# Sharing the evacuation of the second-half attention output bank between the Scalar and Vector engines in the middle batches

A Trainium2 kernel in raw Bass, reviewed for correctness before it was run.

## The reference

~~~python
import numpy as np
import jax
import jax.numpy as jnp
def _softmax(x, axis=-1):
    return jax.nn.softmax(x, axis=axis)
def _gelu(x):
    return jax.nn.gelu(x, approximate=True)
def _silu(x):
    return jax.nn.silu(x)
def _sigmoid(x):
    return jax.nn.sigmoid(x)
def _layernorm(x, axis=-1, eps=1e-05):
    m = jnp.mean(x, axis=axis, keepdims=True)
    v = jnp.var(x, axis=axis, keepdims=True)
    return (x - m) / jnp.sqrt(v + eps)
def _scatter_add(tgt, idx, src, axis=0):
    return tgt.at[idx].add(src)
def _segment_sum(src, seg, n):
    return jax.ops.segment_sum(src, seg, n)
kernel_name = 'mk_seq_postln_d1_jaxref_r4_2717a1'
def setup_inputs(seed: int=0):
    np.random.seed(seed)
    _w = jnp.asarray
    def _L0_attn_setup():
        import jax, jax.numpy as jnp
        import numpy as np
        HIDDEN = 256
        HEADS = 16
        HEAD_DIM = HIDDEN // HEADS
        ROPE_BASE = 10000.0
        def _rope_cos_sin(seq_len, dim):
            inv_freq = 1.0 / ROPE_BASE ** (jnp.arange(0, dim, 2, dtype=jnp.float32) / dim)
            t = jnp.arange(seq_len, dtype=jnp.float32)
            freqs = jnp.einsum('i,j->ij', t, inv_freq)
            emb = jnp.concatenate([freqs, freqs], axis=-1)
            return (jnp.cos(emb), jnp.sin(emb))
        def _apply_rope(x, cos, sin):
            x1, x2 = (x[..., 0::2], x[..., 1::2])
            c = cos[..., :x1.shape[-1]]
            s = sin[..., :x1.shape[-1]]
            return jnp.concatenate([x1 * c - x2 * s, x1 * s + x2 * c], axis=-1)
        key = jax.random.key(seed)
        ks = jax.random.split(key, 9)
        B, S = (4, 512)
        lim = 1.0 / np.sqrt(HIDDEN)
        def lin(kw, kb):
            W = jax.random.uniform(kw, (HIDDEN, HIDDEN), jnp.float32, -lim, lim)
            b = jax.random.uniform(kb, (HIDDEN,), jnp.float32, -lim, lim)
            return (W, b)
        Wq, bq = lin(ks[0], ks[1])
        Wk, bk = lin(ks[2], ks[3])
        Wv, bv = lin(ks[4], ks[5])
        Wo, bo = lin(ks[6], ks[7])
        x = jax.random.normal(ks[8], (B, S, HIDDEN), jnp.float32)
        return {'x': x, 'Wq': Wq, 'bq': bq, 'Wk': Wk, 'bk': bk, 'Wv': Wv, 'bv': bv, 'Wo': Wo, 'bo': bo}
    _L0_attn_in = _L0_attn_setup()
    def _L0_ffn_setup():
        import jax, jax.numpy as jnp
        import numpy as np
        EPS = 1e-05
        def _quantize(W):
            gamma = jnp.mean(jnp.abs(W))
            return jnp.clip(jnp.round(W / (gamma + EPS)), -1.0, 1.0)
        key = jax.random.key(seed)
        k_x, k_w1, k_b1, k_w2, k_b2 = jax.random.split(key, 5)
        n_embd = 256
        d_ff = 4 * n_embd
        B, S = (4, 1024)
        bound1 = 1.0 / np.sqrt(n_embd)
        bound2 = 1.0 / np.sqrt(d_ff)
        x = jax.random.normal(k_x, (B, S, n_embd), dtype=jnp.float32)
        W1 = jax.random.uniform(k_w1, (d_ff, n_embd), jnp.float32, -bound1, bound1)
        b1 = jax.random.uniform(k_b1, (d_ff,), jnp.float32, -bound1, bound1)
        W2 = jax.random.uniform(k_w2, (n_embd, d_ff), jnp.float32, -bound2, bound2)
        b2 = jax.random.uniform(k_b2, (n_embd,), jnp.float32, -bound2, bound2)
        return {'x': x, 'W1': W1, 'b1': b1, 'W2': W2, 'b2': b2}
    _L0_ffn_in = _L0_ffn_setup()
    _d = {'L0_attn_x': _L0_attn_in['x'], 'L0_attn_Wq': _L0_attn_in['Wq'], 'L0_attn_bq': _L0_attn_in['bq'], 'L0_attn_Wk': _L0_attn_in['Wk'], 'L0_attn_bk': _L0_attn_in['bk'], 'L0_attn_Wv': _L0_attn_in['Wv'], 'L0_attn_bv': _L0_attn_in['bv'], 'L0_attn_Wo': _L0_attn_in['Wo'], 'L0_attn_bo': _L0_attn_in['bo'], 'L0_ffn_W1': _L0_ffn_in['W1'], 'L0_ffn_b1': _L0_ffn_in['b1'], 'L0_ffn_W2': _L0_ffn_in['W2'], 'L0_ffn_b2': _L0_ffn_in['b2']}
    _x0 = _d['L0_attn_x']
    _d['L0_attn_x'] = jax.random.normal(jax.random.fold_in(jax.random.key(seed), 1), (16, 1024, 256), dtype=_x0.dtype)
    del _x0
    return _d
def reference(L0_attn_x, L0_attn_Wq, L0_attn_bq, L0_attn_Wk, L0_attn_bk, L0_attn_Wv, L0_attn_bv, L0_attn_Wo, L0_attn_bo, L0_ffn_W1, L0_ffn_b1, L0_ffn_W2, L0_ffn_b2):
    def _L0_attn_ref(x, Wq, bq, Wk, bk, Wv, bv, Wo, bo):
        import jax, jax.numpy as jnp
        import numpy as np
        HIDDEN = 256
        HEADS = 16
        HEAD_DIM = HIDDEN // HEADS
        ROPE_BASE = 10000.0
        def _rope_cos_sin(seq_len, dim):
            inv_freq = 1.0 / ROPE_BASE ** (jnp.arange(0, dim, 2, dtype=jnp.float32) / dim)
            t = jnp.arange(seq_len, dtype=jnp.float32)
            freqs = jnp.einsum('i,j->ij', t, inv_freq)
            emb = jnp.concatenate([freqs, freqs], axis=-1)
            return (jnp.cos(emb), jnp.sin(emb))
        def _apply_rope(x, cos, sin):
            x1, x2 = (x[..., 0::2], x[..., 1::2])
            c = cos[..., :x1.shape[-1]]
            s = sin[..., :x1.shape[-1]]
            return jnp.concatenate([x1 * c - x2 * s, x1 * s + x2 * c], axis=-1)
        B, S, _ = x.shape
        scale = HEAD_DIM ** (-0.5)
        def proj(W, b):
            y = jnp.einsum('bsd,ed->bse', x, W) + b
            return y.reshape(B, S, HEADS, HEAD_DIM).transpose(0, 2, 1, 3)
        q = proj(Wq, bq)
        k = proj(Wk, bk)
        v = proj(Wv, bv)
        cos, sin = _rope_cos_sin(S, HEAD_DIM)
        cos = cos[None, None]
        sin = sin[None, None]
        q = _apply_rope(q, cos, sin) * scale
        k = _apply_rope(k, cos, sin)
        attn = jnp.einsum('bhsd,bhtd->bhst', q, k)
        attn = jax.nn.softmax(attn, axis=-1)
        out = jnp.einsum('bhst,bhtd->bhsd', attn, v)
        out = out.transpose(0, 2, 1, 3).reshape(B, S, HIDDEN)
        return jnp.einsum('bsd,ed->bse', out, Wo) + bo
    def _L0_ffn_ref(x, W1, b1, W2, b2):
        import jax, jax.numpy as jnp
        import numpy as np
        EPS = 1e-05
        def _quantize(W):
            gamma = jnp.mean(jnp.abs(W))
            return jnp.clip(jnp.round(W / (gamma + EPS)), -1.0, 1.0)
        Wq1 = _quantize(W1)
        Wq2 = _quantize(W2)
        h = jax.nn.relu(jnp.einsum('bsd,fd->bsf', x, Wq1) + b1)
        out = jnp.einsum('bsf,df->bsd', h, Wq2) + b2
        return out
    x = L0_attn_x
    x = _layernorm(x + _L0_attn_ref(x, L0_attn_Wq, L0_attn_bq, L0_attn_Wk, L0_attn_bk, L0_attn_Wv, L0_attn_bv, L0_attn_Wo, L0_attn_bo), axis=-1)
    x = _layernorm(x + _L0_ffn_ref(x, L0_ffn_W1, L0_ffn_b1, L0_ffn_W2, L0_ffn_b2), axis=-1)
    return x
_drawn_inputs = setup_inputs
def setup_inputs(seed=0):
    import zlib
    import numpy as np
    out = dict(_drawn_inputs(seed))
    spreads = {}
    factors = {'L0_attn_Wq': 8.0,
     'L0_attn_bq': 8.0,
     'L0_attn_Wk': 8.0,
     'L0_attn_bk': 8.0,
     'L0_attn_Wv': 4.871,
     'L0_ffn_b1': 21.642,
     'L0_ffn_b2': 64.0,
     'L0_attn_bv': 4.683,
     'L0_attn_bo': 2.807}
    for name, (base, spread) in spreads.items():
        noise = np.random.default_rng([zlib.crc32(name.encode()), seed]).standard_normal(out[name].shape)
        drawn = base * np.exp(spread * noise) if base else spread * noise
        out[name] = jnp.asarray(drawn.astype(out[name].dtype))
    for name, factor in factors.items():
        out[name] = (out[name] * factor).astype(out[name].dtype)
    return out
~~~

## The kernel before

This version passed the check below.

Parts that the change does not touch are left out, as marked.

~~~python
import numpy as np
import concourse.bass as bass
from concourse import mybir
from contextlib import ExitStack
B, S, D = 16, 1024, 256
H, HD = 16, 16
F = 1024
P = 128
G = 4
HG = H // G
TQ = S // G
TL = TQ // P
TT = S // P
KC = D // P
FT = F // P
QH = 2
NQ = S // QH
STEPS = QH * TT
VW = HD + 1
PARTS = 2
TERMS = 3
ROWS = TERMS * HD
MROWS = 2
UPPER = P // 2
RING = 3
SC_BANKS = 2
MS_BANKS = 3
HALF = HG // 2
Q_PARTS = [0, 0, 1]
K_PARTS = [0, 1, 0]
EPS = 1e-5
Q_SCALE = HD ** -0.5
NS1 = HG * TT * 2
OWN_STEPS = 4
HALF_TILES = NS1 // QH
IN_WAIT = 12
TERNARY_PIECES = 4
JOBS_BEHIND = ("e0", "o0", "v0", "t3a", "f0", "f2", "g0", "g2")
PROJ_JOBS = {1: [{2: "e0", 3: "e1", 4: "o0", 5: "o1", 6: "v0", 7: "v1"}],
             2: [{0: "e0", 1: "e1", 2: "o0", 3: "o1", 4: "v0", 5: "v1"}, {8: "e0", 9: "e1", 10: "o0", 11: "o1", 12: "v0", 13: "v1"}]}
TAIL_JOBS = {0: "t3a", 1: "t3b", 6: "t4", 8: "f0", 9: "f1", 10: "f2", 11: "f3", 12: "g0", 13: "g1", 14: "g2", 15: "g3"}
SPLIT_STEP = 14
SECOND_SPLIT_STEP = 5
RECIP_AT = (10, 3)
FIRST_RECIP_AT = (11, 3)
HEADS_SIDE_BY_SIDE = (0, 2, 1, 3)
LOW_STEPS = {61: 0, 62: 1}
FIRST_NORM = {(1, 1): "sum 0", (1, 2): "sum 1", (1, 3): "stats 0", (3, 2): "stats 1", (3, 3): "moments 0"}
SECOND_SUMS = {(15, 1): "sum 0", (15, 2): "sum 1"}
LAST_PERIOD = 11
LAST_JOBS = {0: "t3a", 1: "t3b", 6: "t4", 7: "f0", 8: "f1", 9: "f2", 10: "f3", 13: "g0", 14: "g1", 15: "g2", 16: "g3"}
LAST_FIRST_NORM = {(1, 1): "sum 0", (1, 2): "sum 1", (2, 1): "stats 0", (2, 3): "stats 1", (3, 0): "moments 0"}
LAST_SECOND_NORM = {(16, 1): "sum 0", (16, 2): "sum 1", (17, 1): "stats 0", (17, 3): "stats 1", (18, 0): "moments 0"}
LAST_RECIP_AT = (3, 3)
LAST_LOW_AT = (6, 2)
SECOND_NORM = {(6, 1): "stats 0", (8, 1): "stats 1", (8, 3): "moments 0"}
NORM_BEFORE_LAST = {(0, 1): "stats 0", (0, 3): "stats 1", (2, 0): "moments 0"}
MAXIMA_AT = {(OWN_STEPS, 0): "combine 1", (OWN_STEPS, 1): "turn 1",
# ... lines 59 to 108 left out
FIRST_TILES = in_first_unit()
FIRST_ORDER = [*range(0, HALF_TILES, 2), *range(1, HALF_TILES, 2)]
# ... lines 111 to 126 left out
def build(nc, x, xt, wqk, bqk, wv, bvc, wo, bo, w1, b1, w2, b2, rope, ident, out):
# ... lines 128 to 130 left out
    ALU = mybir.AluOpType
    ACT = mybir.ActivationFunctionType
    AX = mybir.AxisListType
    qk_d = nc.dram_tensor("qk_parts", (B, 2, D, PARTS, S), fp32).ap()
    v_d = nc.dram_tensor("v_ones", (B, G, P, TT * HG * VW), fp32).ap()
    at_d = nc.dram_tensor("attention", (B, G, P, S), fp32).ap()
    rd_d = nc.dram_tensor("reciprocals", (B, G, H, TQ), fp32).ap()
    m_d = nc.dram_tensor("maxima", (B, G, QH, MROWS, HG * S), fp32).ap()
    with ExitStack() as ctx:
        def sb(name, shape, dt=fp32):
            return ctx.enter_context(nc.sbuf_tensor(name, shape, dt))
        def pb(name, shape):
            return ctx.enter_context(nc.psum_tensor(name, shape, fp32))
        def sem(name):
            return ctx.enter_context(nc.semaphore(name))
# ... lines 146 to 207 left out
        wv_raw = os_[:, :, :].rearrange("p i t -> p (i t)")
        sc = [pb(f"sc{i}", [P, NQ]) for i in range(SC_BANKS)]
        ms = [pb(f"ms{i}", [P, 512]) for i in range(MS_BANKS)]
        ob = pb("ob", [P, NQ])
        job = [pb(f"job{i}", [P, 512]) for i in range(2)]
        free_banks = sc + ms
# ... lines 214 to 230 left out
        small = rot[:, 1, 1, :]
        low_den, low_rden, mid_den, mid_rden, high_rden = (small[:, begin:end] for begin, end in ((0, 32), (32, 64), (64, 80), (80, 96), (96, 112)))
        late = cs_sb[:, :, :].rearrange("p i s -> p (i s)").rearrange("p (n t f) -> p n t f", t=TL, f=D)
        x_of = {2: xb, 3: xt_sb}
        y_of = {2: y, 3: late[:, 0]}
        st_of = {2: st, 3: small[:, 112:124].rearrange("p (t f) -> p t f", f=6)}
        mv_of = {2: mv, 3: small[:, 124:128].rearrange("p (t f) -> p t f", f=2)}
        ve_of = {2: ve, 3: small[:, 128:130]}
        rstd_of = {2: rstd, 3: small[:, 130:132]}
        h1_of = {2: h1, 3: late[:, 1]}
        h1b_of = {2: h1b, 3: late[:, 2]}
        h1_t_of = {2: h1_t, 3: [part[:, :, :].rearrange("p c t -> p (c t)") for part in xt_r]}
        hid_of = [hid[0], hid[1], h1_f[:, :].rearrange("p (k t) -> p k t", t=TQ), ao]
        hid_r_of = {2: hid_r, 3: [part[0][:, :, :].rearrange("p h (n t) -> p (h n) t", t=TQ) for part in (qa, ka)]}
        names = """weights_loaded weights_high weights_low xt_high xt_low rope_loaded bias_scaled bias_spread bias_ready bias_folded consts_loaded w1_loaded w2_loaded w1_again w2_again abs_summed sums_ready thresholds_set thr_half signs_done ternary_done
            ones_set halves_done rows_set powers_set xt_loaded v_half even_ready even_taken odd_ready odd_taken v_ready v_taken roped products
            rotated parts_done parts_stored v_stored
            first_rows mx_cleared m_stored m_loaded s1_ready s1_taken max_done mx_turned negated high_done mx_taken
            s2_ready exp_done pv_done o_taken ob_zero
            wo_high wo_low att_scaled att_high o_loaded den_loaded recip_done rd_stored rd_loaded att_done t3_ready t3_taken y_done stats_done moments_done
            var_done rstd_done h1_centred h1_done t4_ready t4_taken split_high split_low f_ready f_even_taken f_odd_taken hid_high hid_low t6_ready t6_taken
            xn_loaded xb_done h1b_done y2_done stats2_done moments2_done var2_done rstd2_done centred res_done out_stored first_high
            h1_high zeros_made more_weights low_den_loaded low_inverted low_kept low_loaded low_done
            mid_den_loaded mid_inverted mid_kept mid_loaded mid_done den_turned den_inverted spread_done high_scaled""".split()
        s = {n: sem(n) for n in names}
        qk_loaded = [sem(f"qk_loaded{i}") for i in range(RING + 1)]
        v_loaded = [sem(f"v_loaded{i}") for i in range(2)]
        first_stored = [sem(f"first_stored{i}") for i in range(G)]
        first_loaded = [sem(f"first_loaded{i}") for i in range(G)]
        at_stored = [sem(f"at_stored{i}") for i in range(QH)]
        def upto(b, g, each, n):
            return b * (G * each) + (g * each + n)
        block = ctx.enter_context(nc.Block())
        QK_DMAS = 2 * 2 * TERMS
# ... lines 265 to 267 left out
            return (b * G + g) % RING
        def loads_of(b, g):
            if b == B - 1 and g >= 2:
                return (1 if g == 2 else (b * G + 2) // RING + 1) * 16 * QK_DMAS
            return ((b * G + g) // RING + 1) * 16 * QK_DMAS
        four_from = (B * G - 1) * HG * STEPS + HG * OWN_STEPS
        three_from = B * G * HG * STEPS - HG * (G * STEPS - min(LOW_STEPS))
        def score_bank(n):
            if n < four_from:
                return sc[n % SC_BANKS]
            return four_banks[n % 4] if n < three_from else three_banks[(n - three_from) % 3]
        def scores_before(n):
            if n < four_from:
                return n + 1 - SC_BANKS
            return 1 + max(m for m in range(n - 5, n) if score_bank(m) is score_bank(n) or m == n - 5)
        def values_of(b, g, qh):
            return (QH * g + qh) % 2 if b == B - 1 else g % 2
        def parts_stored_before(b, g):
            return upto(b, g, 32, 0) - 32 * G
        def operand(ring, b, g, j, rows):
            base = j // HALF * UPPER
            return ring[slot_of(b, g)][base:base + rows, j % HALF, :]
        pairs_of = {"sums 2": ms[0:2], "sums 3": (sc[1], ob), "job": job, "turned": (sc[0], ms[2])}
        first_layer_at = {(2, 0): "sums 2", (2, 1): "sums 3", (2, 2): "job", (2, 3): "sums 2",
                          (3, 0): "sums 3", (3, 1): "job", (3, 2): "sums 2", (3, 3): "sums 3"}
        second_layer_at = {2: "turned", 3: "job"}
        def turned_at(g):
            return [bank[:, (g - 2) * TQ:(g - 1) * TQ] for bank in pairs_of["turned"]]
        def sums_of(g):
            return [bank[:, 0:TQ] for bank in pairs_of[f"sums {g}"]]
        def result_of(b, g):
# ... lines 299 to 342 left out
        def _(sp):
# ... lines 344 to 361 left out
            def first_heads_out(g):
                sp.wait_ge(s["parts_done"], g + 1)
                first_parts_out(g, 0, P // G)
            def first_parts_out(g, begin, end):
                for i in range(2):
                    sp.dma_start(qk_d[0, i].rearrange("(p e) a t -> p e a t", e=2)[begin:end, :, :, g * TQ:(g + 1) * TQ],
                                 first_parts[g][begin:end, i].bitcast(fp32)).then_inc(first_stored[g], 16)
            def proj_out(b, g):
                v_out(b, g)
# ... lines 371 to 374 left out
            def load_qk(b, g):
                if g == 0:
                    sp.wait_ge(s["v_stored"], upto(b, G, 16, 0))
                    sp.wait_ge(s["parts_stored"], parts_stored_before(b, G))
                wait_used(sp, s["s2_ready"], upto(b, g, HG * STEPS, (1 - RING) * HG * STEPS))
                load_rows(b, g, slice(0, S), qk_loaded[slot_of(b, g)])
            def load_v(b, g, qh=0):
                i = values_of(b, g, qh)
                sp.dma_start(v_sb[i][:, :, :, :].rearrange("p t h c -> p (t h c)"), v_d[b, half_at(b, g, qh)[0]]
                             ).then_inc(v_loaded[i], 16)
            def move_maxima(b, g, qh):
                sp.wait_ge(s["mx_taken"], upto(b, g, QH, qh + 1))
                for m in range(MROWS):
                    sp.dma_start(m_d[b, g, qh, m].rearrange("(r q c) -> q r c", q=P // 32, c=32), nm[:, m, :].bitcast(fp32)
                                 ).then_inc(s["m_stored"], 16)
                sp.wait_ge(s["m_stored"], upto(b, g, QH * 32, (qh + 1) * 32))
                unit_, into = half_at(b, g, qh)
                for half in range(2):
                    base = half * UPPER + ROWS
                    sp.dma_start(qa[slot_of(b, unit_)][base:base + MROWS, :, into * NQ:(into + 1) * NQ].bitcast(fp32),
                                 m_d[b, g, qh][:, half * HALF * S:(half + 1) * HALF * S].rearrange("m (h t) -> m h t", t=S)[:, :, qh * NQ:(qh + 1) * NQ]
                                 ).then_inc(s["m_loaded"], 16)
            def store_attention(b, g, qh):
                sp.wait_ge(s["o_taken"], upto(b, g, QH, qh + 1))
                unit_, into = half_at(b, g, qh)
                sp.dma_start(at_d[b, unit_, :, into * NQ:(into + 1) * NQ], at_st[qh][:, :]).then_inc(at_stored[qh], 16)
            def tail_in(b, g):
                if (b, g) != (B - 1, G - 1):
                    wait_used(sp, s["xb_done"], upto(b, g, 1, 0))
                sp.dma_start((xt_sb if (b, g) == (B - 1, G - 1) else xn)[:, :, :], x[b, g * TQ:(g + 1) * TQ].rearrange("(t p) f -> p t f", p=P)
                             ).then_inc(s["xn_loaded"], 16)
            def heads_of(b, g):
                return at_d[b].rearrange("g (j c) s -> (g j) c s", c=P // HG)[:, :, g * TQ:(g + 1) * TQ]
            def load_attention(b, g):
                heads = heads_of(b, g)
                if b == B - 1:
                    for i in range(QH):
                        sp.wait_ge(at_stored[i], upto(b, G // 2, 16, 0))
                else:
                    sp.wait_ge(at_stored[g // QH], upto(b, G, 16, 0))
                sp.dma_start(den[:, :], heads[:, HD, :].rearrange("h (t c) -> h t c", c=H * TQ // P)).then_inc(s["den_loaded"], 16)
                if b == g == 0:
# ... lines 417 to 433 left out
            def tail_out(b, g):
                sp.wait_ge(s["res_done"], upto(b, g, 1, 1))
                sp.dma_start(out[b, g * TQ:(g + 1) * TQ].rearrange("(t p) f -> p t f", p=P), result_of(b, g)[:, :, :]
                             ).then_inc(s["out_stored"], 16)
            def unit(b, g, tail, first, tail_before):
                proj = projected(b, g)
                if len(proj) > 1:
# ... lines 441 to 464 left out
                for at in proj[-1:]:
                    proj_out(*at)
            def batch(b, tail=True, first=False, tail_before=True):
                for g in range(G):
                    unit(b, g, tail, first, tail_before)
# ... lines 470 to 472 left out
            def more_weights():
# ... lines 474 to 476 left out
                for j in range(HG):
                    rows = (H - HG + j) * HD
                    sp.dma_start(high_wo[32 * j:32 * j + HD], wo[rows:rows + HD]).then_inc(s["more_weights"], 16)
            def heads_in_upper(first, number):
                return at_d[B - 1].rearrange("g (j c) s -> (g j) c s", c=P // HG)[first:first + number, :, upper]
            def load_low():
                heads = heads_in_upper(0, 8)
                sp.wait_ge(at_stored[1], upto(B - 1, 3, 16, 0))
                sp.dma_start(low_den, heads[:, HD, :].rearrange("h (t c) -> h t c", c=32)).then_inc(s["low_den_loaded"], 16)
                sp.dma_start(low_heads, heads[:, 0:HD, :]).then_inc(s["low_loaded"], 16)
# ... lines 487 to 493 left out
            def load_mid():
                heads = heads_in_upper(8, 4)
                sp.wait_ge(at_stored[0], upto(B - 1, G, 16, 0))
                sp.dma_start(mid_den, heads[:, HD, :].rearrange("h (t c) -> h t c", c=16)).then_inc(s["mid_den_loaded"], 16)
                for half in range(2):
# ... lines 499 to 508 left out
            def last_batch():
                b = B - 1
                for st_ in range(G * STEPS):
# ... lines 512 to 532 left out
                    if st_ == 6:
                        sp.wait_ge(s["s2_ready"], upto(b, 0, HG * STEPS, 0))
                        load_rows(b, G - 1, slice(0, S), qk_loaded[slot_of(b, G - 1)])
                    for k, r in last_tails_at(st_):
# ... lines 537 to 611 left out
        def _(pe):
            halves = [0]
            turned = [0]
            begun = {}
            def in_halves(banks, terms, phase, first=True, last=True, tell=None):
                if phase == 1 and first:
                    if tell:
# ... lines 619 to 713 left out
            facing = {}
            def cross(pairs, outs, terms, phase, opens=(), stop=False, tell=None):
                for pair in pairs:
                    if pair in facing and facing[pair][0] != phase:
# ... lines 718 to 737 left out
            def low_output(g, phase):
                if (g, phase) == (2, 0):
                    pe.wait_ge(s["low_done"], 1)
                    pe.wait_ge(s["exp_done"], three_from)
                terms = [[(late_tokens(low_heads, g, half ^ phase), wo_sb[:, 0, :]) for half in range(2)]]
                cross([f"sums {g}"], sums_of(g), terms, phase, opens=(0, 1) if (g, phase) == (2, 0) else ())
            def mid_output(phase):
                if phase == 1:
                    pe.wait_ge(s["mid_done"], 1)
                    pe.wait_ge(s["more_weights"], 96)
                    pe.wait_ge(s["exp_done"], B * G * HG * STEPS)
                    pe.wait_ge(s["o_taken"], B * G * QH)
                outs = [None, None]
                terms = [[]]
# ... lines 752 to 755 left out
                cross(["sums 2", "sums 3"], outs, terms, phase, opens=(1,))
            def high_output(g, phase, last=False):
                pe.wait_ge(s["high_scaled"], g - 1)
                terms = [[(late_tokens(high_heads, g, half ^ phase), high_wo) for half in range(2)]]
                cross([f"sums {g}"], sums_of(g), terms, phase, stop=last, tell="t3_ready" if last else None)
            def turn_denominators():
                pe.wait_ge(s["o_taken"], B * G * QH)
                pe.wait_ge(s["exp_done"], B * G * HG * STEPS)
                for c in range(NQ // P):
                    last = nc.tensor.matmul(ms[2][:, HG * c:HG * (c + 1)], at_st[1][:, c * P:(c + 1) * P],
                                            id_sb[:, :].rearrange("p (j i) -> p j i", j=HG)[:, :, HD], start=True, stop=True)
                last.then_inc(s["den_turned"], 1)
            def spread_reciprocals():
                pe.wait_ge(s["den_inverted"], 1)
                pe.wait_ge(s["exp_done"], B * G * HG * STEPS)
                for c in range(NQ // P):
                    for j in range(HG):
# ... lines 773 to 799 left out
            def late_second(g, part, phase):
# ... lines 801 to 810 left out
                terms = [[(hid_r_of[g][low][:, f, (half ^ phase) * P:((half ^ phase) + 1) * P], w2_sb[:, f, :]) for half in range(2)]
                         for f in hidden for low in range(2)]
                cross([pair], [bank[:, 0:TQ] for bank in pairs_of[pair]], terms, phase, (0, 1) if first else (), last, "t6_ready" if last else None)
            def whole(job_, *args):
                for phase in range(2):
                    free = job_(*args[:3], phase, *args[3:])
                return free
            def maximum(tiles):
                for b, g, at, n in tiles:
# ... lines 820 to 823 left out
                    nc.tensor.matmul(ms[upto(b, g, NS1, at) % MS_BANKS][:, :], operand(qa, b, unit_, j, ROWS)[:, qt * P:(qt + 1) * P],
                                     operand(ka, b, unit_, j, ROWS)[:, kh * 512:(kh + 1) * 512], start=True, stop=True
                                     ).then_inc(s["s1_ready"], 1)
            def scores(b, g, st_, j, tiles):
                qh, tt = st_ // TT, st_ % TT
                n = 4 * st_ + j
                if n % (HG * TT) == 0:
                    pe.wait_ge(s["m_loaded"], upto(b, g, QH * 32, (qh + 1) * 32))
                wait_used(pe, s["exp_done"], scores_before(upto(b, g, HG * STEPS, n)))
                if without_maxima(b, g, st_) and n == HG * OWN_STEPS:
                    pe.wait_ge(s["s1_taken"], B * G * NS1)
                unit_, half = half_at(b, g, qh)
                head = head_at(b, g, st_, j)
                nc.tensor.matmul(score_bank(upto(b, g, HG * STEPS, n))[:, :], operand(ka, b, unit_, head, ROWS + MROWS)[:, tt * P:(tt + 1) * P],
                                 operand(qa, b, unit_, head, ROWS + MROWS)[:, half * NQ:(half + 1) * NQ], start=True, stop=True
                                 ).then_inc(s["s2_ready"], 1)
                maximum(tiles)
            def weigh(b, g, st_, begin=0, end=NQ):
                qh, tt = st_ // TT, st_ % TT
                values = values_of(b, g, qh)
                if st_ == 0 or (b == B - 1 and tt == 0):
                    loaded = (g if b == B - 1 else g // 2) + 1
                    pe.wait_ge(v_loaded[values], b * 32 + loaded * 16)
                    if b == 0 and g == 0:
                        pe.wait_ge(s["ob_zero"], 1)
                pe.wait_ge(s["exp_done"], upto(b, g, HG * STEPS, HG * (st_ + 1)))
                if tt == 0:
                    wait_used(pe, s["o_taken"], upto(b, g, QH, qh))
                for j in range(HG):
                    last = nc.tensor.matmul(ob[32 * j:32 * j + VW, begin:end], v_sb[values][:, tt, j, :], prob[st_ % 2][:, j, begin:end],
                                            start=(tt == 0 and begin == 0), stop=(tt == TT - 1 and end == NQ))
                if end == NQ:
                    last.then_inc(s["pv_done"], 1)
            def weigh_before(b, g, st_, first, begin, end):
                if st_ > 0:
                    weigh(b, g, st_ - 1, begin, end)
                elif not (first and g == 0):
                    weigh(b + (g - 1) // G, (g - 1) % G, STEPS - 1, begin, end)
            def run(job_, free):
                stage, at, name = job_
                if stage == "proj":
                    return proj_job(*at, name[0], int(name[1]), free)
                if name[0] == "g":
                    part = int(name[1])
# ... lines 868 to 870 left out
                return tail_job(*at, name, int(name == "t3b"), free)
            def batch(b, tail=True, last=False, first=False):
                free = [("bias_folded", 1), ("thr_half", 1)] + ([("ternary_done", 2 * TERNARY_PIECES)] if b else []) + ([("t6_taken", upto(b, 0, TL, -G * TL))] if tail else [])
                for g in range(G):
                    nxt = not (last and g == G - 1)
                    for st_ in range(STEPS):
                        jobs = jobs_at(b, g, st_, tail)
                        behind = behind_last_pair(jobs)
                        tiles = [maximum_tiles(b, g, 4 * st_ + n, last) for n in range(4)]
                        for j in range(HG):
                            scores(b, g, st_, j, tiles[j])
                            if j == (3 if behind else 1):
                                for job_ in jobs:
                                    free = run(job_, free)
                            if j == 3 and last and g * STEPS + st_ in LOW_STEPS:
                                low_output(2, LOW_STEPS[g * STEPS + st_])
                            if jobs and j == (1 if behind else 3):
                                weigh_before(b, g, st_, first, 0, NQ)
                            elif not jobs and j % 2 == 1:
                                weigh_before(b, g, st_, first, j // 2 * (NQ // 2), (j // 2 + 1) * (NQ // 2))
                return free
            pe.wait_ge(s["ones_set"], 1)
# ... lines 893 to 902 left out
            for i, n in enumerate(FIRST_ORDER):
                if i == HALF_TILES // 2:
                    pe.wait_ge(qk_loaded[0], loads_of(0, 0))
                if i == HALF_TILES // 2 + len(free_banks):
                    pe.wait_ge(s["abs_summed"], 2)
                    nc.tensor.matmul(job[0][:, 0:2], ones[:, :], asum[:, :], start=True, stop=True).then_inc(s["sums_ready"], 1)
                    pe.wait_ge(s["consts_loaded"], 96)
                    pe.wait_ge(s["bias_spread"], KC)
# ... lines 911 to 941 left out
            high_output(3, 1, last=True)
            frees = run(("tail", (end, 1), "g1"), frees)
            turn_norm(2)
            frees = run(("tail", (end, 1), "g2"), frees)
            frees = run(("tail", (end, 1), "g3"), frees)
            late_first(2, 0, 0)
            turn_norm(3)
# ... lines 949 to 968 left out
            late_second(3, 1, 0)
            late_second(3, 0, 1)
            late_second(3, 1, 1)
        @block.scalar
        def _(act):
            def finish(job_):
                stage, at, name = job_
                {"proj": proj_job, "tail": tail_job}[stage](*at, name)
            def exps(b, g, st_, j):
                n = 4 * st_ + j
                act.wait_ge(s["s2_ready"], upto(b, g, HG * STEPS, n + 1))
                if j == 0 and not (b == 0 and g == 0 and st_ < 2):
                    act.wait_ge(s["pv_done"], upto(b, g, STEPS, st_ - 1))
                nc.scalar.activation(prob[st_ % 2][:, head_at(b, g, st_, j), :], score_bank(upto(b, g, HG * STEPS, n))[:, :], ACT.Exp
                                     ).then_inc(s["exp_done"], 1)
            def take_outputs(b, g, qh, begin=0, end=NQ):
                if begin == 0:
                    act.wait_ge(s["pv_done"], upto(b, g, STEPS, (qh + 1) * TT))
                    wait_used(act, at_stored[qh], upto(b, g, 16, 0))
                taken = nc.scalar.activation(at_st[qh][:, begin:end], ob[:, begin:end], ACT.Copy)
                if end == NQ:
                    taken.then_inc(s["o_taken"], 1)
            def split_first(g):
                act.wait_ge(first_loaded[g], 16)
                nc.scalar.activation(first_r[g][0][:, :, :], first_x[g][:, :, :], ACT.Copy).then_inc(s["xt_high"], 1)
            def round_first(g):
                act.wait_ge(s["roped"], 2 * g + 2)
                if g == G - 1:
                    act.wait_ge(first_stored[0], 32)
                for e in range(2):
                    done = nc.scalar.activation(first_parts[g][:, :, e, 0, :], first_rot[g][e], ACT.Copy)
                done.then_inc(s["first_high"], 1)
# ... lines 1001 to 1050 left out
                nc.scalar.activation(hid_of[n][:, 0, :], bank, ACT.Relu, bias=b1_sb[:, 2 * n:2 * n + 1]
                                     ).then_inc(s["f_even_taken"], 1)
            def finish_rest(job_):
                stage, at, name = job_
                if name in ("f1", "f3"):
                    take_hidden(*at, int(name[1]), job[0][:, TQ:2 * TQ])
            def batch(b, tail=True, first=False):
                for g in range(G):
                    for st_ in range(STEPS):
                        taken = []
                        if st_ == TT + 1:
                            take_outputs(b, g, 0)
                        if st_ == 1 and not (first and g == 0):
                            taken = [(b + (g - 1) // G, (g - 1) % G, 1)]
                        in_pieces = jobs_at(b, g, 1, tail) and not behind_last_pair(jobs_at(b, g, 1, tail))
                        for at in taken:
                            take_outputs(*at, 0, NQ // 2 if in_pieces else NQ)
                        exps(b, g, st_, 0)
                        exps(b, g, st_, 1)
                        if in_pieces:
                            for at in taken:
                                take_outputs(*at, NQ // 2)
                        for job_ in jobs_at(b, g, st_, tail):
                            finish(job_)
                        if st_ == SPLIT_STEP:
                            for at in projected_next(b, g):
                                split_x(*at)
                        exps(b, g, st_, 2)
                        exps(b, g, st_, 3)
                        for job_ in jobs_at(b, g, st_, tail):
                            finish_rest(job_)
                        if st_ == SECOND_SPLIT_STEP:
                            for at in projected(b, g)[1:]:
                                split_x(*at)
            split_first(0)
            act.wait_ge(s["weights_loaded"], 48)
            for w, raw in ((wqk_r, wqk_raw), (wv_r, wv_raw)):
                high = w[0][:, :, :, :, :].rearrange("p c i e m -> p (c i e m)") if w is wqk_r else (
# ... lines 1089 to 1095 left out
            for g in range(G):
                for name in ("e1", "o1", "v1"):
                    proj_job(0, g, name, (0, 1), first_banks[name[0]])
                    if name == "o1":
# ... lines 1100 to 1103 left out
                        if g == G - 1:
                            for at in range(2):
                                act.wait_ge(first_stored[at], 32)
                            load_side(act, 0, 0, 0, slice(0, NQ), s["first_rows"])
            round_first(G - 1)
            for n in range(2):
# ... lines 1110 to 1133 left out
        def _(dve):
# ... lines 1135 to 1260 left out
            def take_turned_low(b, g, banks, parts_):
                first = 2 * upto(b - (B - 2), g, 1, 0)
                for half in range(2):
                    dve.wait_ge(s["h1_high"], first + half + 1)
                    last = nc.vector.tensor_tensor(half_of(parts_[1], half), banks[half].rearrange("p (k i) -> p k i", i=UPPER),
                                                   half_of(parts_[0], half), ALU.subtract)
# ... lines 1267 to 1274 left out
            def last_batch():
                b = B - 1
                for st_ in range(G * STEPS):
                    g = st_ // STEPS
                    for part in range(4):
                        maximum(maximum_tiles(b, g, 4 * (st_ % STEPS) + part, True))
                        second_norm(b - 2, G - 1, NORM_BEFORE_LAST.get((st_, part)))
                        for k, r in last_tails_at(st_):
                            second_norm(*last_tail(k), LAST_SECOND_NORM.get((r, part)))
                            first_norm(*last_tail(k), LAST_FIRST_NORM.get((r, part)))
                        chain = maxima_of(b, g, MAXIMA_AT.get((st_ % STEPS, part)))
                        if chain and (g < G - 1 or chain[3] == 1):
                            take_maxima(*chain)
                        for k, r in last_tails_at(st_):
                            if (r, part) == LAST_RECIP_AT and k <= G:
                                invert(*last_tail(k + 1))
                            if (r, part) == LAST_LOW_AT:
                                take_turned_low(*last_tail(k), [bank[:, 0:TQ] for bank in job], h1_t)
                        if (st_, part) == (51, 3):
                            dve.wait_ge(s["low_den_loaded"], 16)
                            nc.vector.reciprocal(low_rden, low_den).then_inc(s["low_inverted"], 1)
                        elif (st_, part) == (59, 3):
                            dve.wait_ge(s["mid_den_loaded"], 16)
                            nc.vector.reciprocal(mid_rden, mid_den).then_inc(s["mid_inverted"], 1)
                        for stage, at, name in last_jobs(st_):
                            if name in ("f1", "f3") and part in (1, 2):
                                p = part - 1
                                take_hidden(*at, int(name[1]) - 1 + p, job[1][:, p * TQ:(p + 1) * TQ])
            def batch(b, tail=True, tail_before=True):
                for g in range(G):
                    before = b - 1 + (g - 1) // G, (g - 1) % G
                    for st_ in range(STEPS):
                        for part in range(4):
                            maximum(maximum_tiles(b, g, 4 * st_ + part, False))
                            if tail if g else tail_before:
                                second_norm(*before, SECOND_NORM.get((st_, part)))
                            if tail:
                                first_norm(b - 1, g, FIRST_NORM.get((st_, part)))
                            chain = maxima_of(b, g, MAXIMA_AT.get((st_, part)))
                            if chain:
                                take_maxima(*chain)
                            if (st_, part) == (RECIP_AT if b else FIRST_RECIP_AT) and prepared(b, g)[0] >= 0:
                                invert(*prepared(b, g))
                            if tail:
                                second_norm(b - 1, g, SECOND_SUMS.get((st_, part)))
                            for stage, at, name in jobs_at(b, g, st_, tail):
                                if stage == "proj" and part == 1:
                                    take_key_half(*at, name)
                                elif name in ("f1", "f3") and part in (1, 2):
                                    p = part - 1
# ... lines 1325 to 1340 left out
            nc.vector.memset(mx[:, :], 0.0).then_inc(s["mx_cleared"], 1)
            def first_maxima(begin, end):
                for i in range(begin, end):
                    j, qt, kh = tile_of(FIRST_ORDER[i])
                    dve.wait_ge(s["s1_ready"], i + 1)
                    nc.vector.reduce_max(mxp[0][:, kh, j * TT + qt:j * TT + qt + 1], free_banks[i % len(free_banks)][:, :], AX.X).then_inc(s["s1_taken"], 1)
            nc.vector.memset(ob[:, :], 0.0).then_inc(s["ob_zero"], 1)
            nc.vector.memset(v_st[:, :, :, :, :].rearrange("p g t h c -> p (g t h c)"), 1.0)
            nc.vector.memset(ones[:, :], 1.0).then_inc(s["ones_set"], 1)
# ... lines 1350 to 1394 left out
            dve.wait_ge(s["den_turned"], 1)
            nc.vector.reciprocal(high_rden, ms[2][:, 0:HG * NQ // P]).then_inc(s["den_inverted"], 1)
            dve.wait_ge(s["spread_done"], 1)
            dve.wait_ge(s["o_taken"], B * G * QH)
            for n in range(2):
                columns = slice(n * TQ, (n + 1) * TQ)
                nc.vector.tensor_tensor(high_heads[:, columns], sc[0][:, columns], at_st[1][:, columns], ALU.mult).then_inc(s["high_scaled"], 1)
            for p in range(2):
                take_hidden(B - 1, 1, 2 + p, job[1][:, p * TQ:(p + 1) * TQ])
# ... lines 1404 to 1434 left out
        def _(pool):
# ... lines 1436 to 1589 left out
            def unit(b, g, tail, tail_before):
# ... lines 1591 to 1641 left out
                if prepared(b, g)[0] >= 0:
                    normalise(*prepared(b, g))
            def batch(b, tail=True, tail_before=True):
                for g in range(G):
                    unit(b, g, tail, tail_before)
# ... lines 1647 to 1686 left out
def rope_table():
# ... lines 1688 to 1693 left out
    return np.ascontiguousarray(np.tile(table, (H, 1, 1, 1)).astype(np.float32))
def kernel(**inputs):
# ... lines 1696 to 1721 left out
    args = [nc.dram_tensor(n, v.shape, mybir.dt.from_np(v.dtype), kind="ExternalInput").ap() for n, v in arrays.items()]
    args.append(nc.dram_tensor("out", (B, S, D), mybir.dt.float32, kind="ExternalOutput").ap())
# ... lines 1724 to 1727 left out
~~~

## The change

In batches 1 to 14, the change takes half of the `ob` evacuation for a unit's second query half off the Scalar engine, which also runs all the exponentials. The Vector engine copies columns 0 to 255 into `at_st[1]` early in the next unit. The Scalar engine copies columns 256 to 511 after the first two exponentials of step 1. A new semaphore, `o_left_taken`, holds back the store of `at_st[1]` and the next accumulation into `ob` until the left half is out; batch 0 and the last batch keep the old path.

~~~diff
--- before.py
+++ after.py
@@ -245,9 +245,9 @@
         names = """weights_loaded weights_high weights_low xt_high xt_low rope_loaded bias_scaled bias_spread bias_ready bias_folded consts_loaded w1_loaded w2_loaded w1_again w2_again abs_summed sums_ready thresholds_set thr_half signs_done ternary_done
             ones_set halves_done rows_set powers_set xt_loaded v_half even_ready even_taken odd_ready odd_taken v_ready v_taken roped products
             rotated parts_done parts_stored v_stored
             first_rows mx_cleared m_stored m_loaded s1_ready s1_taken max_done mx_turned negated high_done mx_taken
-            s2_ready exp_done pv_done o_taken ob_zero
+            s2_ready exp_done pv_done o_taken o_left_taken ob_zero
             wo_high wo_low att_scaled att_high o_loaded den_loaded recip_done rd_stored rd_loaded att_done t3_ready t3_taken y_done stats_done moments_done
             var_done rstd_done h1_centred h1_done t4_ready t4_taken split_high split_low f_ready f_even_taken f_odd_taken hid_high hid_low t6_ready t6_taken
             xn_loaded xb_done h1b_done y2_done stats2_done moments2_done var2_done rstd2_done centred res_done out_stored first_high
             h1_high zeros_made more_weights low_den_loaded low_inverted low_kept low_loaded low_done
@@ -279,8 +279,10 @@
         def scores_before(n):
             if n < four_from:
                 return n + 1 - SC_BANKS
             return 1 + max(m for m in range(n - 5, n) if score_bank(m) is score_bank(n) or m == n - 5)
+        def left_taken_by(b, g):
+            return upto(b - 1, g, 1, 1) if 0 < b < B - 1 else 0
         def values_of(b, g, qh):
             return (QH * g + qh) % 2 if b == B - 1 else g % 2
         def parts_stored_before(b, g):
             return upto(b, g, 32, 0) - 32 * G
@@ -395,8 +397,10 @@
                                  m_d[b, g, qh][:, half * HALF * S:(half + 1) * HALF * S].rearrange("m (h t) -> m h t", t=S)[:, :, qh * NQ:(qh + 1) * NQ]
                                  ).then_inc(s["m_loaded"], 16)
             def store_attention(b, g, qh):
                 sp.wait_ge(s["o_taken"], upto(b, g, QH, qh + 1))
+                if qh == 1:
+                    wait_used(sp, s["o_left_taken"], left_taken_by(b + (g + 1) // G, (g + 1) % G))
                 unit_, into = half_at(b, g, qh)
                 sp.dma_start(at_d[b, unit_, :, into * NQ:(into + 1) * NQ], at_st[qh][:, :]).then_inc(at_stored[qh], 16)
             def tail_in(b, g):
                 if (b, g) != (B - 1, G - 1):
@@ -848,8 +852,10 @@
                         pe.wait_ge(s["ob_zero"], 1)
                 pe.wait_ge(s["exp_done"], upto(b, g, HG * STEPS, HG * (st_ + 1)))
                 if tt == 0:
                     wait_used(pe, s["o_taken"], upto(b, g, QH, qh))
+                    if qh == 0:
+                        wait_used(pe, s["o_left_taken"], left_taken_by(b, g))
                 for j in range(HG):
                     last = nc.tensor.matmul(ob[32 * j:32 * j + VW, begin:end], v_sb[values][:, tt, j, :], prob[st_ % 2][:, j, begin:end],
                                             start=(tt == 0 and begin == 0), stop=(tt == TT - 1 and end == NQ))
                 if end == NQ:
@@ -980,10 +986,10 @@
                 if j == 0 and not (b == 0 and g == 0 and st_ < 2):
                     act.wait_ge(s["pv_done"], upto(b, g, STEPS, st_ - 1))
                 nc.scalar.activation(prob[st_ % 2][:, head_at(b, g, st_, j), :], score_bank(upto(b, g, HG * STEPS, n))[:, :], ACT.Exp
                                      ).then_inc(s["exp_done"], 1)
-            def take_outputs(b, g, qh, begin=0, end=NQ):
-                if begin == 0:
+            def take_outputs(b, g, qh, begin=0, end=NQ, first=True):
+                if first:
                     act.wait_ge(s["pv_done"], upto(b, g, STEPS, (qh + 1) * TT))
                     wait_used(act, at_stored[qh], upto(b, g, 16, 0))
                 taken = nc.scalar.activation(at_st[qh][:, begin:end], ob[:, begin:end], ACT.Copy)
                 if end == NQ:
@@ -1062,15 +1068,19 @@
                             take_outputs(b, g, 0)
                         if st_ == 1 and not (first and g == 0):
                             taken = [(b + (g - 1) // G, (g - 1) % G, 1)]
                         in_pieces = jobs_at(b, g, 1, tail) and not behind_last_pair(jobs_at(b, g, 1, tail))
+                        shared = 0 < b < B - 1
                         for at in taken:
-                            take_outputs(*at, 0, NQ // 2 if in_pieces else NQ)
+                            if not shared:
+                                take_outputs(*at, 0, NQ // 2 if in_pieces else NQ)
                         exps(b, g, st_, 0)
                         exps(b, g, st_, 1)
-                        if in_pieces:
-                            for at in taken:
+                        for at in taken:
+                            if shared:
                                 take_outputs(*at, NQ // 2)
+                            elif in_pieces:
+                                take_outputs(*at, NQ // 2, first=False)
                         for job_ in jobs_at(b, g, st_, tail):
                             finish(job_)
                         if st_ == SPLIT_STEP:
                             for at in projected_next(b, g):
@@ -1299,14 +1309,20 @@
                         for stage, at, name in last_jobs(st_):
                             if name in ("f1", "f3") and part in (1, 2):
                                 p = part - 1
                                 take_hidden(*at, int(name[1]) - 1 + p, job[1][:, p * TQ:(p + 1) * TQ])
+            def take_left_output(b, g):
+                dve.wait_ge(s["pv_done"], upto(b, g, STEPS, STEPS))
+                wait_used(dve, at_stored[1], upto(b, g, 16, 0))
+                nc.vector.tensor_copy(at_st[1][:, 0:NQ // 2], ob[:, 0:NQ // 2]).then_inc(s["o_left_taken"], 1)
             def batch(b, tail=True, tail_before=True):
                 for g in range(G):
                     before = b - 1 + (g - 1) // G, (g - 1) % G
                     for st_ in range(STEPS):
                         for part in range(4):
                             maximum(maximum_tiles(b, g, 4 * st_ + part, False))
+                            if (st_, part) == (0, 1) and 0 < b < B - 1:
+                                take_left_output(b + (g - 1) // G, (g - 1) % G)
                             if tail if g else tail_before:
                                 second_norm(*before, SECOND_NORM.get((st_, part)))
                             if tail:
                                 first_norm(b - 1, g, FIRST_NORM.get((st_, part)))
~~~

## The check

The check is the build for the chip, then a run in the instruction-level simulator with its race detector on. The run must end, and the outputs must be finite and agree with the reference within bounds. The ways it can end:

A. it passes
B. a data race: two accesses to the same memory (SBUF, PSUM or DRAM) that nothing orders, a PSUM bank conflict among them
C. a semaphore race: a wait that different increments can meet, or an increment or clear that is not ordered with a wait and can change what the wait sees
D. deadlock or hang: instructions wait on each other for ever, whether the build finds the cycle, the simulator stops, or the run times out
E. NaN or inf turns up in an output or on the way
F. wrong values: finite, but they differ from the reference by more than the check allows
G. a read of memory that was never written or still holds another tile's data, or an access out of bounds
H. the build refuses the kernel: no space, an operand or instruction that the hardware rules do not allow, or a check of the builder such as low-precision accumulation
I. the chip stops the program with an error

## The review, before the run

**Counts of `o_left_taken`.** The Vector engine increments it once per unit for b = 1..14, so 56 times in all. `left_taken_by(b, g)` is `(b-1)*4 + g + 1`.
- Unit (1,0) copies the left half of (0,3) and brings the count to 1. `store_attention(0,3,1)` waits for `left_taken_by(1,0)` = 1.
- `store_attention(14,2,1)` waits for 56, the last increment.
- `store_attention(14,3,1)` gets 0. That is right, because in batch 15 `shared` is false and the Scalar engine takes all of `ob`.
- Only one engine increments the semaphore, in order, so no other increment can satisfy a wait.

**`at_st[1]`.** The two engines write disjoint columns. Both wait for `at_stored[1]` to reach `upto(b, g, 16, 0)`, so every earlier store has finished. The DMA out waits for both `o_taken` and `o_left_taken`. Safe.

**`ob`, matmul against reads.** Both copies wait for `pv_done` of the last step. The next `start=True` group in `weigh` waits for `o_taken` and, at `qh == 0`, for `o_left_taken`. The qh = 1 group of the same unit comes later on the same engine and still waits for the full Scalar copy of qh = 0. Safe.

**Waits in `take_outputs`.** With `first=True` the right-half call keeps its `pv_done` and `at_stored` waits. The unshared two-piece path passes `first=False` for its second piece. `o_taken` still rises once per half, since `end == NQ`.

**Deadlock.** The Vector engine blocks at (0,1) after two maxima tiles.
- Without jobs at step 0, PE finishes the previous unit's last `weigh` after slot 3.
- The visible constants imply about one tile per slot: 64 tiles, 64 slots, 16 in `OWN_STEPS`. With `MS_BANKS = 3`, tile 3 needs only tile 0 taken, which has happened.
- `scores` at slot 3 needs only the exponentials of slots 0 and 1.
- At step 1 PE may wait for `o_taken` after `scores` j = 3. The Scalar engine reaches its copy after the exponential of j = 1.
- No cycle found.

**Numerics and build.** `tensor_copy` from fp32 PSUM is exact, as the Copy activation was. All 128 rows of `ob` are initialised by the memset. The semaphore list has room for one more. The Vector instruction has one PSUM input.

**`ob`, Vector read against Scalar read.** This is the place that deserves the least trust. `ob` is `[P, NQ]` fp32, 512 × 4 bytes, exactly one 2 KiB bank. `ob[:, 0:NQ // 2]` on Vector and `ob[:, NQ // 2:NQ]` on Scalar touch the same bank in all four quadrants. The Trainium skill's PSUM page says two engines in one bank and quadrant at once collide, read against read included and disjoint columns included.

Does anything order the two reads? Both wait for the same `pv_done`, and neither waits for the other. `act` never waits for `o_left_taken`, and `take_left_output` precedes the Scalar copy with no `o_taken` wait for it.

The indirect route is the ring of maxima banks. The Scalar copy follows `exps(b, g, 1, 1)`, hence the PE score at slot 5. Before that score PE has issued tile 4, which waits only for tile 1. The Vector engine takes tile 1 before the left copy. Tile 5 would wait for tile 2, which follows the copy, but `scores` issues `maximum(tiles)` after its own matmul. The chain therefore falls one slot short.

By timing the reads should stay apart. The left copy takes about 0.4 µs after `pv_done`, while the Scalar engine still has a 512-column exponential to run after a later score. So a check that looks only for overlap in time, or only for pairs with a write, would accept this. A check that demands an ordering for bank accesses would not. In the visible code, Scalar and Vector normally read different banks: hidden tiles go through `job[0]` and `job[1]`. Where they share a bank, as in `take_turned_low`, a wait on `h1_high` orders them.

Chances: A 0.42, B 0.49, C 0.01, D 0.03, E 0.01, F 0.02, G 0.01, H 0.01, I 0.00.

Forecast: B

## The result

The version failed with a data race.

~~~text
PsumBankConflict: PSUM bank conflict (core 0): Activation READ(ob) and the earlier DVE READ(ob) both use PSUM bank 5, partitions 0-31, and nothing orders them: the earlier instruction is DVE instruction #390 and engine Activation is only synchronized with DVE instructions through #389. Two engines may not access one 2048-byte PSUM bank within the same 32-partition quadrant at the same time, reads included and whether or not their bytes overlap (here partitions 0-127 on DVE and 0-127 on Activation): the bank is one single-ported RAM per partition and the hardware does not arbitrate. On trn2 the NEFF runs to completion and NRT reports TRAINIUM_NC_ERROR_TYPE_PSUM_COLLISION (NRT_EXEC_COMPLETED_WITH_ERR, code 1004), a colliding read can return corrupted data and a colliding Activation or DVE write is mostly dropped; measured for every pairing of a PE write, an Activation read or write and a DVE read or write in one block, clean across quadrants and across banks. Order the two with a semaphore wait, or put them on different banks. (neuron-cc's scheduler fences such pairs, in a pass concourse does not run; Tile serializes the accesses to each PSUM bank.)
Prior Instruction I-54626 : DVE TensorCopy wait:S[at_stored1]>=48 out=[dt.float32@at_st1_set:[[512, 128], [1, 256]]] in=[dt.float32@ob_set:[[512, 128], [1, 256]]]  update:S[o_left_taken]++1
Current Instruction I-43101 : ACT Activation wait:S[at_stored1]>=48 out=[dt.float32@at_st1_set+256:[[512, 128], [1, 256]]] in=[dt.float32@ob_set+256:[[512, 128], [1, 256]], 0, 1, 0] func=ActivationFunctionType.Copy  update:S[o_taken]++1
~~~

## The repair

A later version passed the same check. Against the failing version:

~~~diff
--- before.py
+++ after.py
@@ -1071,18 +1071,19 @@
                         in_pieces = jobs_at(b, g, 1, tail) and not behind_last_pair(jobs_at(b, g, 1, tail))
                         shared = 0 < b < B - 1
                         for at in taken:
                             if not shared:
                                 take_outputs(*at, 0, NQ // 2 if in_pieces else NQ)
                         exps(b, g, st_, 0)
                         exps(b, g, st_, 1)
                         for at in taken:
                             if shared:
+                                act.wait_ge(s["o_left_taken"], left_taken_by(b, g))
                                 take_outputs(*at, NQ // 2)
                             elif in_pieces:
                                 take_outputs(*at, NQ // 2, first=False)
                         for job_ in jobs_at(b, g, st_, tail):
                             finish(job_)
                         if st_ == SPLIT_STEP:
                             for at in projected_next(b, g):
                                 split_x(*at)
                         exps(b, g, st_, 2)
~~~

## Why

**The lines.** The change gives the two halves of one bank to two engines. `take_left_output` has the Vector engine run `nc.vector.tensor_copy(at_st[1][:, 0:NQ // 2], ob[:, 0:NQ // 2])`. In the `shared` case the Scalar engine runs `take_outputs(*at, NQ // 2)`, which reads `ob[:, NQ // 2:NQ]`. `ob` is `[P, NQ]` in fp32 with `NQ` = 512, which is 2048 bytes per partition, or one whole bank. The columns are disjoint, but bank and partitions are the same.

**What orders them.** Nothing does. Both copies wait for the same `pv_done` value and for `at_stored[1]`. The new semaphore holds back the store on `sp` and the next accumulation on `pe`, but no wait on `act` names `o_left_taken`.

**Which trip.** Both instructions in the message wait for `at_stored1` >= 48. The wait value is `upto(b, g, 16, 0)` = 64b + 16g, and 48 means b = 0, g = 3. That is the output of unit (0,3), taken out in unit (1,0), the first unit where `0 < b < B - 1` holds.

**Why it is short by one.** The message says that Activation is synchronized with Vector instructions through #389, and the copy is #390. The code fits this if one maxima tile goes with each slot.
- The Scalar copy follows `exps(b, g, 1, 1)`, so it follows the score of slot 5.
- Before that score, PE has issued the tile of slot 4. With `MS_BANKS = 3` that tile needs tile 1 to have been taken.
- The Vector engine takes tile 1 at part 1 of step 0, directly before `take_left_output`.
- The tile of slot 5 would need tile 2, which lies after the copy, but `scores` issues `maximum(tiles)` after its own matmul.

So the inherited order ends at the instruction in front of the copy.

**The repair.** One line does it: `act.wait_ge(s["o_left_taken"], left_taken_by(b, g))`, placed before the Scalar copy. In unit (1,0) it waits for 1, and in unit (b, g) for 4(b-1) + g + 1. That is exactly the count after that unit's own left copy. The increment is attached to the `tensor_copy`, so the Scalar read starts only once the Vector read is complete. This is a real ordering of the two reads, not a way round the checker, and the later version passed the same check.

The opposite direction was already ordered. The next left copy waits for a later `pv_done`. PE reaches that value only after its wait on `o_taken`, which the Scalar copy raises.

The added wait closes no cycle. The Vector copy stands in step 0 and needs PE's last `weigh` of the previous unit, issued in that same step. It does not need the Scalar copy of step 1.

**Lines unconnected with the fault.** The `first=True` parameter, the `o_left_taken` waits on `sp` and `pe`, and the unshared path are untouched by the repair. After the repair `o_taken` for the second half already implies `o_left_taken`, so the waits on `sp` and `pe` look redundant in the shared units. Removing them is not run.

**Not settled.** The lines of `maximum` and `maximum_tiles` that carry the waits are left out, so that #389 is the `reduce_max` of tile 1 is an inference. Only the first conflict is reported. The same code runs in all 56 units of batches 1 to 14, but no message shows the later ones.

## On a chip

It can do harm if the two reads overlap in time. The tool message and the Trainium skill's page "PSUM — Partial Sum Buffer" both say that two engines reading one bank and quadrant at once raise `PSUM_COLLISION` with status 1004, and that colliding reads can return wrong data, even at disjoint columns. Whether the copies would in fact overlap on a chip is not shown by any run; no wait in the failing version prevents it.

## The review in hindsight

The review forecast the right letter and named the right pair of instructions. The deciding step was to ask of the two reads "Does anything order the two reads?" and then to follow the indirect route, the ring of maxima banks, with numbers. Its finding, "The chain therefore falls one slot short", agrees with the message, where the Scalar engine is synchronized through #389 and the copy is #390. It also saw that disjoint columns do not help, because `ob` fills one bank.

The weak part is the weight given to timing. The review wrote that "a check that looks only for overlap in time, or only for pairs with a write, would accept this" and left 0.42 on a pass. Yet it had already cited the rule that read against read counts, and had found no wait in the printed code that orders the pair. The figure "about 0.4 µs after `pv_done`" also assumes that the Vector engine is already standing at its copy when `pv_done` arrives. The ring that the review traced guarantees, when the Scalar copy comes, no more than that tile 1 has been taken; the left copy may still be running or not yet begun.

## What to carry to other kernels

When the evacuation of a PSUM tensor is split between two engines, check the two readers against each other, not only each reader against the matmul that writes and the store that follows. Disjoint columns in one 2 KiB bank and the same quadrants can still conflict, so check that one reader is ordered after the other's completion, or that the halves lie in different banks or different quadrants. Waiting for the same producer orders nothing between two consumers, and an indirect chain through other buffers has to be counted out to the very instruction, since here it ended one short.
